# A change to a kernel

A Trainium2 kernel in Tile. Each change is traced through the code before it is run; then its result is given, and at the end why.

## The reference

~~~python
import numpy as np
import jax
import jax.numpy as jnp
def _softmax(x, axis=-1):
    return jax.nn.softmax(x, axis=axis)
def _gelu(x):
    return jax.nn.gelu(x, approximate=True)
def _silu(x):
    return jax.nn.silu(x)
def _sigmoid(x):
    return jax.nn.sigmoid(x)
def _layernorm(x, axis=-1, eps=1e-05):
    m = jnp.mean(x, axis=axis, keepdims=True)
    v = jnp.var(x, axis=axis, keepdims=True)
    return (x - m) / jnp.sqrt(v + eps)
def _scatter_add(tgt, idx, src, axis=0):
    return tgt.at[idx].add(src)
def _segment_sum(src, seg, n):
    return jax.ops.segment_sum(src, seg, n)
kernel_name = 'mk_gnn_resnorm_d1_gnn_r8_62d724'
def setup_inputs(seed: int=0):
    np.random.seed(seed)
    _w = jnp.asarray
    def _rec_inputs():
        import jax
        import jax.numpy as jnp
        _gk = jax.random.key(seed)
        x = -0.0003929 + 0.9999 * jax.random.normal(jax.random.fold_in(_gk, 1), (8192, 256), jnp.float32)
        src = jax.random.randint(jax.random.fold_in(_gk, 2), (131072,), 0, 8192, jnp.int32)
        dst = jax.random.randint(jax.random.fold_in(_gk, 3), (131072,), 0, 8192, jnp.int32)
        _o = jnp.argsort(dst, stable=True)
        src = src[_o]
        dst = dst[_o]
        edge_attr_64 = 8.74812e-05 + 1.00005 * jax.random.normal(jax.random.fold_in(_gk, 12), (131072, 64), jnp.float32)
        return (x, src, dst, edge_attr_64)
    x, src, dst, edge_attr_64 = _rec_inputs()
    def _L0_gnn_setup():
        import math
        import jax, jax.numpy as jnp
        import numpy as np
        N, C, E, ED, B, H = (8192, 256, 131072, 64, 256, 4)
        NPG = N // B
        BN_EPS = 1e-05
        def _bn(h, gamma, beta):
            return h * (gamma / jnp.sqrt(1.0 + BN_EPS)) + beta
        key = jax.random.key(seed)
        ks = jax.random.split(key, 16)
        g = lambda k, shape, fan: (jax.random.normal(k, shape) / np.sqrt(fan)).astype(jnp.float32)
        x = jax.random.normal(ks[0], (N, C), dtype=jnp.float32)
        edge_index = jax.random.randint(ks[1], (2, E), 0, N)
        edge_attr = jax.random.normal(ks[2], (E, ED), dtype=jnp.float32)
        batch = jnp.repeat(jnp.arange(B), NPG)
        return {'x': x, 'edge_attr': edge_attr, 'w_e': g(ks[3], (ED, C), ED), 'b_e': jnp.zeros((C,), jnp.float32), 'w1': g(ks[4], (C, C), C), 'b1': jnp.zeros((C,), jnp.float32), 'w2': g(ks[5], (C, C), C), 'b2': jnp.zeros((C,), jnp.float32), 'bn1_g': jnp.ones((C,), jnp.float32), 'bn1_b': jnp.zeros((C,), jnp.float32), 'in_w': g(ks[6], (3 * C, C), C), 'in_b': jnp.zeros((3 * C,), jnp.float32), 'out_w': g(ks[7], (C, C), C), 'out_b': jnp.zeros((C,), jnp.float32), 'bn2_g': jnp.ones((C,), jnp.float32), 'bn2_b': jnp.zeros((C,), jnp.float32), 'm_w1': g(ks[8], (C, 2 * C), C), 'm_b1': jnp.zeros((2 * C,), jnp.float32), 'm_w2': g(ks[9], (2 * C, C), 2 * C), 'm_b2': jnp.zeros((C,), jnp.float32), 'bn3_g': jnp.ones((C,), jnp.float32), 'bn3_b': jnp.zeros((C,), jnp.float32), 'edge_index': edge_index, 'batch': batch}
    _L0_gnn_all = _L0_gnn_setup()
    _L0_gnn_in = {k: v for k, v in _L0_gnn_all.items() if k in ('w_e', 'b_e', 'w1', 'b1', 'w2', 'b2', 'bn1_g', 'bn1_b', 'in_w', 'in_b', 'out_w', 'out_b', 'bn2_g', 'bn2_b', 'm_w1', 'm_b1', 'm_w2', 'm_b2', 'bn3_g', 'bn3_b')}
    del _L0_gnn_all
    return {'x': x, 'src': src, 'dst': dst, 'edge_attr_64': edge_attr_64, 'L0_gnn_w_e': _L0_gnn_in['w_e'], 'L0_gnn_b_e': _L0_gnn_in['b_e'], 'L0_gnn_w1': _L0_gnn_in['w1'], 'L0_gnn_b1': _L0_gnn_in['b1'], 'L0_gnn_w2': _L0_gnn_in['w2'], 'L0_gnn_b2': _L0_gnn_in['b2'], 'L0_gnn_bn1_g': _L0_gnn_in['bn1_g'], 'L0_gnn_bn1_b': _L0_gnn_in['bn1_b'], 'L0_gnn_in_w': _L0_gnn_in['in_w'], 'L0_gnn_in_b': _L0_gnn_in['in_b'], 'L0_gnn_out_w': _L0_gnn_in['out_w'], 'L0_gnn_out_b': _L0_gnn_in['out_b'], 'L0_gnn_bn2_g': _L0_gnn_in['bn2_g'], 'L0_gnn_bn2_b': _L0_gnn_in['bn2_b'], 'L0_gnn_m_w1': _L0_gnn_in['m_w1'], 'L0_gnn_m_b1': _L0_gnn_in['m_b1'], 'L0_gnn_m_w2': _L0_gnn_in['m_w2'], 'L0_gnn_m_b2': _L0_gnn_in['m_b2'], 'L0_gnn_bn3_g': _L0_gnn_in['bn3_g'], 'L0_gnn_bn3_b': _L0_gnn_in['bn3_b']}
def reference(x, src, dst, edge_attr_64, L0_gnn_w_e, L0_gnn_b_e, L0_gnn_w1, L0_gnn_b1, L0_gnn_w2, L0_gnn_b2, L0_gnn_bn1_g, L0_gnn_bn1_b, L0_gnn_in_w, L0_gnn_in_b, L0_gnn_out_w, L0_gnn_out_b, L0_gnn_bn2_g, L0_gnn_bn2_b, L0_gnn_m_w1, L0_gnn_m_b1, L0_gnn_m_w2, L0_gnn_m_b2, L0_gnn_bn3_g, L0_gnn_bn3_b):
    import jax
    import jax.numpy as jnp
    def _L0_gnn_ref(x, edge_attr, w_e, b_e, w1, b1, w2, b2, bn1_g, bn1_b, in_w, in_b, out_w, out_b, bn2_g, bn2_b, m_w1, m_b1, m_w2, m_b2, bn3_g, bn3_b, edge_index, batch):
        import math
        import jax, jax.numpy as jnp
        import numpy as np
        N, C, E, ED, B, H = (8192, 256, 131072, 64, 256, 4)
        NPG = N // B
        BN_EPS = 1e-05
        def _bn(h, gamma, beta):
            return h * (gamma / jnp.sqrt(1.0 + BN_EPS)) + beta
        src, dst = (edge_index[0], edge_index[1])
        ea = edge_attr @ w_e + b_e
        msg = jax.nn.relu(x[src] + ea)
        agg = jax.ops.segment_sum(msg, dst, num_segments=N)
        t = x + agg
        h_local = jax.nn.relu(t @ w1 + b1) @ w2 + b2
        h_local = _bn(h_local + x, bn1_g, bn1_b)
        hd = x.reshape(B, NPG, C)
        qkv = hd @ in_w.T + in_b
        q, k, v = jnp.split(qkv, 3, axis=-1)
        dh = C // H
        rs = lambda a: a.reshape(B, NPG, H, dh).transpose(0, 2, 1, 3)
        q, k, v = (rs(q), rs(k), rs(v))
        scores = jnp.einsum('bhqd,bhkd->bhqk', q, k) / np.sqrt(dh)
        attn = jax.nn.softmax(scores, axis=-1)
        o = jnp.einsum('bhqk,bhkd->bhqd', attn, v).transpose(0, 2, 1, 3).reshape(B, NPG, C)
        h_attn = (o @ out_w.T + out_b).reshape(N, C)
        h_attn = _bn(h_attn + x, bn2_g, bn2_b)
        out = h_local + h_attn
        out = out + (jax.nn.relu(out @ m_w1 + m_b1) @ m_w2 + m_b2)
        return _bn(out, bn3_g, bn3_b)
    edge_index = jnp.stack([src, dst])
    batch0 = jnp.zeros((8192,), jnp.int32)
    x = _layernorm(x + _L0_gnn_ref(x, edge_attr_64, L0_gnn_w_e, L0_gnn_b_e, L0_gnn_w1, L0_gnn_b1, L0_gnn_w2, L0_gnn_b2, L0_gnn_bn1_g, L0_gnn_bn1_b, L0_gnn_in_w, L0_gnn_in_b, L0_gnn_out_w, L0_gnn_out_b, L0_gnn_bn2_g, L0_gnn_bn2_b, L0_gnn_m_w1, L0_gnn_m_b1, L0_gnn_m_w2, L0_gnn_m_b2, L0_gnn_bn3_g, L0_gnn_bn3_b, edge_index, batch0), axis=-1)
    return x
_drawn_inputs = setup_inputs
def setup_inputs(seed=0):
    import zlib
    import numpy as np
    out = dict(_drawn_inputs(seed))
    spreads = {'L0_gnn_b_e': (0.0, 0.1),
     'L0_gnn_b1': (0.0, 0.724),
     'L0_gnn_b2': (0.0, 0.568),
     'L0_gnn_bn1_g': (1.0, 0.2),
     'L0_gnn_bn1_b': (0.0, 0.624),
     'L0_gnn_in_b': (0.0, 0.464),
     'L0_gnn_out_b': (0.0, 0.577),
     'L0_gnn_bn2_g': (1.0, 0.554),
     'L0_gnn_bn2_b': (0.0, 0.637),
     'L0_gnn_m_b1': (0.0, 0.8),
     'L0_gnn_m_b2': (0.0, 0.697),
     'L0_gnn_bn3_g': (1.0, 0.2),
     'L0_gnn_bn3_b': (0.0, 0.8)}
    factors = {}
    for name, (base, spread) in spreads.items():
        noise = np.random.default_rng([zlib.crc32(name.encode()), seed]).standard_normal(out[name].shape)
        drawn = base * np.exp(spread * noise) if base else spread * noise
        out[name] = jnp.asarray(drawn.astype(out[name].dtype))
    for name, factor in factors.items():
        out[name] = (out[name] * factor).astype(out[name].dtype)
    return out
~~~

## The kernel

This version passes the check below. Parts that the changes do not touch are left out, as marked.

~~~python
from contextlib import ExitStack
import concourse.bass as bass
import concourse.tile as tile
from concourse import mybir
from concourse.bass import ds
from concourse.masks import make_identity
from concourse._compat import with_exitstack
FP = mybir.dt.float32
I32 = mybir.dt.int32
AF = mybir.ActivationFunctionType
ALU = mybir.AluOpType
AX = mybir.AxisListType
PSUM = bass.MemoryType.PSUM
DRAM = bass.MemoryType.DRAM
PE = mybir.EngineType.PE
P = 128
N, C, E, ED, H, NPG = 8192, 256, 131072, 64, 4, 32
DH = C // H
KC = C // P
BE = 1024
NB = E // BE
NH = 4
WN = P // NH
TJ = BE // NH // P
TB = NH * TJ
QR = 32
EQ = P // QR
NPB = N // NB
WB = 160
WL = 48
CH = 512
NCH = N // CH
BPC = NB // NCH
TN = CH // P
GT = P // NPG
NX = 20
BUFS = 6
RUN = 3
FETCHED = [44, 54, 64, 76, 86, 98]
FROM = 26
ND = 2
NV = 24
TAIL = 104
SPLIT = 122
AGG_ROWS = N + 2 * P
AHEAD = 10.0
LATE = 12.0
TAIL_LATE = 9.9
STARTS = [4.8, 7.5, 13.2, 17.0, 20.5]
TE = 1
RS = 1.0 / (1.0 + 1e-5) ** 0.5
LN_EPS = 1e-5
REST = -1.0
PAUSE = -2.0
AFTER = -3.0
def slack(b):
    p = min(max(0.5, b / NB), (b + 1) / NB) if b < NB // 2 else max(min(0.5, (b + 1) / NB), b / NB)
    return min(WL, -8 * (-(2 + 2 * WL * (p * (1 - p)) ** 0.5) // 8))
SLACK = [int(slack(b)) for b in range(NB)]
def first_node(b):
    return b * NPB - SLACK[b]
def window(b):
    return NPB + 2 * SLACK[b]
VECS = ["b1", "b2", "bn1_g", "bn1_b", "in_b", "out_b", "bn2_g", "bn2_b", "m_b1", "m_b2", "bn3_g", "bn3_b"]
@with_exitstack
def gnn_kernel(ctx: ExitStack, tc: tile.TileContext, x, src, dst, edge_attr, w, out):
    nc = tc.nc
    const = ctx.enter_context(tc.tile_pool(name="const", bufs=1))
    dram = ctx.enter_context(tc.tile_pool(name="dram", bufs=1, space=DRAM))
    srcd = const.tile([P, ND * NH, TJ], I32, name="srcd")
    for b in range(ND):
        for m in range(EQ):
            (nc.sync, nc.scalar)[m % 2].dma_start(
                srcd[m * QR : (m + 1) * QR, b * NH : (b + 1) * NH, :],
                src[b * BE : (b + 1) * BE].rearrange("(g j r m) -> m r g j", j=TJ, r=QR, m=EQ)[m],
            )
    ident = const.tile([P, P], FP, name="ident")
    make_identity(nc, ident)
    iota_n = const.tile([P, WB], FP, name="iota_n")
    nc.gpsimd.iota(iota_n, pattern=[[1, WB]], base=0, channel_multiplier=0, allow_small_or_imprecise_dtypes=True)
    iota_p = const.tile([P, 1], FP, name="iota_p")
    nc.gpsimd.iota(iota_p, pattern=[[0, 1]], base=0, channel_multiplier=1, allow_small_or_imprecise_dtypes=True)
    eps_t = const.tile([P, 1], FP, name="eps_t")
    nc.vector.memset(eps_t, LN_EPS)
    sel = const.tile([P, P], FP, name="sel")
    nc.vector.memset(sel, 0.0)
    for h in range(2):
        nc.vector.memset(sel[h * ED : h * ED + 1, :], 1.0)
    xb = dram.tile([N, C], FP, name="xb")
    agg = dram.tile([AGG_ROWS, C], FP, name="agg")
    srci = const.tile([P, NB, TB], I32, name="srci")
    rel = const.tile([P, NB, TB], FP, name="rel")
    wrow = const.tile([P, NB], FP, name="wrow")
    width = const.tile([1, 1], I32, name="width")
    we = const.tile([P, C], FP, name="we")
    be = const.tile([P, C], FP, name="be")
    w1 = const.tile([P, KC, C], FP, name="w1")
    w2 = const.tile([P, KC, C], FP, name="w2")
    mw1 = const.tile([P, KC, 2 * C], FP, name="mw1")
    mw2 = const.tile([P, 2 * KC, C], FP, name="mw2")
    inT = const.tile([P, KC, 3 * C], FP, name="inT")
    outT = const.tile([P, KC, C], FP, name="outT")
    nrows = sum(w[v].shape[0] // P for v in VECS)
    vec = const.tile([P, nrows], FP, name="vec")
    col = {}
    r = 0
    for v in VECS:
# ... lines 108 to 110 left out
    def v_(name, i=0, n=1):
        return vec[:, col[name][0] + i : col[name][0] + i + n]
    bd = const.tile([P, TN, H, GT, NPG], FP, name="bd")
    s1 = const.tile([P, KC], FP, name="s1")
    s2 = const.tile([P, KC], FP, name="s2")
    s3 = const.tile([P, KC], FP, name="s3")
    s12 = const.tile([P, KC], FP, name="s12")
    cA = const.tile([P, KC], FP, name="cA")
    c3 = const.tile([P, KC], FP, name="c3")
    diag = const.tile([P, KC, P], FP, name="diag")
    c3row = const.tile([P, C], FP, name="c3row")
    fast = ExitStack()
    epool = fast.enter_context(tc.tile_pool(name="edge", bufs=1))
    npool = fast.enter_context(tc.tile_pool(name="node", bufs=1))
    pps = fast.enter_context(tc.tile_pool(name="fast_ps", bufs=1, space=PSUM))
    def bank():
        return pps.tile([P, CH], FP, name="at", tag="at", bufs=4)
    def bank2():
        return pps.tile([P, 2, CH], FP, name="pe", tag="pe", bufs=2)
    xs_of, fetches, marks, mark_at, setup = {}, [], [], [0.0, 0], [True]
    def mark(ps, ins):
        if marks and marks[-1][1] is ps.tensor:
            marks.pop()
        marks.append([mark_at[0], ps.tensor, ins])
    def matmul(ps, *args, **kw):
        mark(ps, nc.tensor.matmul(ps, *args, **kw).ins)
    def turn(ps, *args):
        ins = nc.tensor.transpose(ps, *args).ins
        if setup[0]:
            mark(ps, ins)
    def begin(t, spread=0.0):
        new = marks[mark_at[1] :]
        for i, m in enumerate(new):
            m[0] += spread * (i + 1) / len(new)
        mark_at[:] = [t, len(marks)]
    def hold_fetches():
        i = 0
        former = None
        for n, fetch in fetches:
            if former:
                tc.add_manual_dep(
                    fetch, former.name,
                    mybir.DependencyInfo(mybir.DependencyClass.NoSync, mybir.DependencyReason.DATA), reason="in order",
                )
            while i < len(marks) and marks[i][0] <= n * 1.254 - AHEAD:
                i += 1
            former = fetch
            if i:
                tc.add_manual_dep(
                    fetch, marks[i - 1][2].name,
                    mybir.DependencyInfo(mybir.DependencyClass.Sync, mybir.DependencyReason.DATA), reason="hold",
                )
    def gather(b):
        xs = epool.tile([P, NH, TJ, C], FP, name="xs", tag="xs", bufs=BUFS)
        for h in range(NH):
            for j in range(TJ):
                if b in FETCHED and h * TJ + j == TB - 1:
                    continue
                idx = srcd[:, b * NH + h, j : j + 1] if b < ND else srci[:, b, h * TJ + j : h * TJ + j + 1]
                fetches.append((
                    b * TB + h * TJ + j,
                    nc.gpsimd.indirect_dma_start(
                        out=xs[:, h, j, :],
                        out_offset=None,
                        in_=x if b < NX else xb[:, :],
                        in_offset=bass.IndirectOffsetOnAxis(ap=idx, axis=0),
                    ).ins,
                ))
        xs_of[b] = xs
    last_src = const.tile([P, P], I32, name="last_src")
    xf_of = {}
    def row_stream():
        for b in FETCHED:
            xf = xf_of[b] = epool.tile([P, C], FP, name="xf", tag="xf", bufs=2)
            for r in range(QR):
                _, rows = nc.values_load_multi_w_load_instructions(
                    last_src[b : b + 1, r * EQ : (r + 1) * EQ], engines=[mybir.EngineType.SP], min_val=0, max_val=N - 1,
                    skip_runtime_bounds_check_because="src holds rows of x, as for the gathers",
                )
                for m, row in enumerate(rows):
                    nc.sync.dma_start(xf[m * QR + r : m * QR + r + 1, :], xb[ds(row, 1), :])
                yield
    rows_to_come = row_stream()
    quota = [0]
    def fetch_rows(b):
        quota[0] += RUN if b >= FROM else 0
    def some_rows():
        if quota[0]:
            quota[0] -= 1
            next(rows_to_come, None)
    ea_of = {}
    def load_edges(b):
        ea = ea_of[b] = epool.tile([P, QR + NH * EQ * ED], FP, name="ea", tag="ea", bufs=4)
        for j in range(TJ):
            for i in range(ED // QR):
                p0, c0 = j * ED + i * QR, (1 - i) * QR
                nc.sync.dma_start(
                    ea[p0 : p0 + QR, c0 : c0 + NH * EQ * ED].rearrange("r (g d) -> r g d", g=NH),
                    edge_attr[b * BE : (b + 1) * BE, :].rearrange("(g j r m) d -> j r g (m d)", j=TJ, r=QR, m=EQ)[j],
                )
    gather(0)
    gather(1)
    eaT_of, spots = {}, []
    def between():
        for do in spots:
            do()
    def edge_transpose(b):
        ea = ea_of.pop(b)
        eaT = eaT_of[b] = epool.tile([P, NH * EQ, QR], FP, name="eaT", tag="eaT", bufs=2)
        nc.vector.transpose(eaT, ea[:, QR:].rearrange("p (g d) -> p g d", d=ED)[:, :, :QR])
    pe_of, msg_of, oh_of, pw_of, newest = {}, {}, {}, {}, {}
    def edge_products(b, pairs=range(0, NH, 2)):
        eaT = eaT_of[b].rearrange("p (h m) r -> p h (m r)", h=NH)
        for h in pairs:
            pe = bank2().rearrange("p i (u c) -> p i u c", u=2)
            half = [slice(i * ED, (i + 1) * ED) for i in range(2)]
            if b < NX:
                for i, rows in enumerate(half):
                    matmul(
                        pe[:, i], sel[rows, :], be[rows, None, :].to_broadcast([ED, 2, C]), start=True, stop=False, skip_group_check=True
                    )
            for u in range(2):
                for i, rows in enumerate(half):
                    matmul(
                        pe[:, i, u, :], eaT[rows, h + u], we[rows, :], start=(b >= NX), stop=True, skip_group_check=True
                    )
            pe_of[b, h] = pe
    loaded = [3]
    def next_edges(b):
        if b < NB:
            edge_transpose(b)
        ahead = 2 + (b >= 24) + (b >= 26)
        while loaded[0] < min(b + ahead, NB - 1):
            loaded[0] += 1
            load_edges(loaded[0])
        fetch_rows(b - 2)
    def edge_messages(b, pairs=range(0, NH, 2), of_pair=range(2)):
        xs = xs_of[b]
        if b not in msg_of:
            msg_of[b] = xs
        msg = msg_of[b]
        n = 2 if b < NB - 1 else 1
        for h in pairs:
            pe = pe_of[b, h]
            for u in of_pair[::n]:
                hs = slice(h + u, h + u + n)
                if h + u + n == NH and b in FETCHED:
                    for us, js, rows in (
                        (slice(0, 2), slice(0, TJ - 1), xs[:, h:]), (slice(0, 1), slice(TJ - 1, TJ), xs[:, h:]),
                        (slice(1, 2), slice(TJ - 1, TJ), xf_of[b]),
                    ):
                        rows = rows[:, None, None, :] if rows is xf_of[b] else rows[:, us, js].rearrange("p u i c -> p i u c")
                        nc.vector.tensor_add(
                            msg[:, h:][:, us, js].rearrange("p u i c -> p i u c"), pe[:, js, us, :], rows
                        )
                    nc.scalar.activation(msg[:, hs], msg[:, hs], AF.Relu)
                    continue
                for js in [slice(0, TJ)] if n == 2 or h + u < NH - 1 else [slice(j, j + 1) for j in range(TJ)]:
                    nc.vector.tensor_add(
                        msg[:, hs, js].rearrange("p u i c -> p i u c"), pe[:, js, u : u + n, :],
                        xs[:, hs, js].rearrange("p u i c -> p i u c"),
                    )
                    nc.scalar.activation(msg[:, hs, js], msg[:, hs, js], AF.Relu)
        between()
    def edge_hot(b):
        oh = oh_of[b] = epool.tile([P, TB, WN], FP, name="oh", tag="oh", bufs=2)
        for t0 in range(0, TB, TB // 2):
            ts = slice(t0, t0 + TB // 2)
            nc.vector.tensor_tensor(
                oh[:, ts],
                iota_n[:, None, :WN].to_broadcast([P, TB // 2, WN]),
                rel[:, b, ts, None].to_broadcast([P, TB // 2, WN]),
                ALU.is_equal,
            )
    def group_sums(pw, i, b, turns):
        for h, j in turns:
            matmul(
                pw[h * WN : (h + 1) * WN, i, :], oh_of[b][:, h * TJ + j, :], msg_of[b][:, h, j, :],
                start=(j == 0), stop=(j == TJ - 1), skip_group_check=True,
            )
    def some_sums(b, turns):
        if b not in pw_of:
            pw_of[b] = pps.tile([P, 2, C], FP, name="pw", tag="at", bufs=4)
        group_sums(pw_of[b], 0, b, turns)
    def pair_sums(i, blocks):
        if not i:
            pw_of[blocks[0]] = pps.tile([P, 2, C], FP, name="pw", tag="at", bufs=4)
        group_sums(pw_of[blocks[0]], i, blocks[i], [(h, j) for j in range(TJ) for h in range(NH)])
    def edge_sums(blocks):
        n = len(blocks)
        pw = pw_of.pop(blocks[0], None)
        if pw is None:
            pw = pps.tile([P, 2, C], FP, name="pw", tag="at", bufs=4)
            for i, b in enumerate(blocks):
                group_sums(pw, i, b, [(h, j) for j in range(TJ) for h in range(NH)])
        ws = epool.tile([P, 2, C], FP, name="ws", tag="ws", bufs=2)
        newest["ws"] = nc.scalar.copy(ws[:, :n], pw[:, :n]).ins
        oh2 = epool.tile([P, 2, WB], FP, name="oh2", tag="oh2")
        for i, b in enumerate(blocks):
            wn = window(b)
            nc.vector.tensor_scalar(oh2[:, i, :wn], iota_n[:, :wn], wrow[:, b : b + 1], None, ALU.is_equal)
        return blocks, ws, oh2
    def edge_place(blocks, ws, oh2):
        l2 = pps.tile([P, KC, C], FP, name="l2", tag="at", bufs=4)
        last = len(blocks) - 1
        n = first_node(blocks[0])
        for i, b in enumerate(blocks):
            at, wn = first_node(b) - n, window(b)
            for k in range(KC):
                matmul(
                    l2[:, k, at : at + wn], ws[:, i, k * P : (k + 1) * P], oh2[:, i, :wn],
                    start=(i == 0 and k == 0), stop=(i == last), skip_group_check=True,
                )
        end = max(first_node(b) + window(b) for b in blocks)
# ... lines 325 to 329 left out
    chunk = [{} for _ in range(NCH)]
    stated = [True]
    def load_nodes(n0, st, pool):
        xn = st["xn"] = pool.tile([P, TN, C], FP, name="xn", tag="xn", bufs=4)
        nc.sync.dma_start(xn, x[ds(n0, CH), :].rearrange("(t p) c -> p t c", p=P))
    with tc.tile_pool(name="setup", bufs=1) as sp:
        srci_r = npool.tile([P, BE], I32, name="srci_r", tag="y")
        nc.sync.dma_start(srci_r, src.rearrange("(s e) -> s e", s=NB))
        load_edges(0)
        dsti_r = npool.tile([P, BE], I32, name="dsti_r", tag="h1")
        for h in range(2):
            nc.sync.dma_start(we[h * ED : (h + 1) * ED, :], w["w_e"])
        load_edges(1)
        nc.sync.dma_start(be, w["b_e"][None, :].to_broadcast([P, C]))
        nc.sync.dma_start(dsti_r, dst.rearrange("(s e) -> s e", s=NB))
        nc.sync.dma_start(last_src, src.rearrange("(s e) -> s e", s=NB)[:, BE - P :])
        in_r = npool.tile([P, 3 * KC, C], FP, name="in_r", tag="m1")
        out_r = npool.tile([P, KC, C], FP, name="out_r", tag="vn")
        vec_r = npool.tile([nrows, P], FP, name="vec_r", tag="pr")
        for v in VECS:
            r, n = col[v]
            nc.sync.dma_start(vec_r[r : r + n, :], w[v].rearrange("(r p) -> r p", p=P))
        nc.sync.dma_start(in_r, w["in_w"].rearrange("(o p) c -> p o c", p=P))
        load_nodes(0, chunk[0], npool)
        nc.sync.dma_start(out_r, w["out_w"].rearrange("(o p) c -> p o c", p=P))
        load_nodes(CH, chunk[1], npool)
        srcf = npool.tile([P, NH * TJ, EQ, QR], FP, name="srcf", tag="zT")
        nc.vector.tensor_copy(srcf, srci_r.rearrange("s (t r m) -> s t m r", r=QR, m=EQ))
        for h in range(NH):
            ps = bank()[:, : TJ * NB].rearrange("p (j s) -> p j s", j=TJ)
            for j in range(TJ):
                nc.tensor.transpose(ps[:, j, :], srcf[:, h * TJ + j].rearrange("s m r -> s (m r)"), ident)
            nc.vector.tensor_copy(srci[:, :, h * TJ : (h + 1) * TJ].rearrange("p s j -> p j s"), ps)
        for b in range(2):
            edge_transpose(b)
            load_edges(b + 2)
        begin(STARTS[0])
        edge_products(0, (0,))
        begin(STARTS[1])
        edge_products(0, (2,))
        next_edges(2)
        edge_messages(0)
        nc.vector.memset(bd, 0.0)
        def turned(rows, cols, no):
            for o in range(0, no, 2):
                ps = bank().rearrange("p (k n) -> p k n", k=KC)
                for i in range(2):
                    for k in range(KC):
                        turn(ps[:, k, i * P : (i + 1) * P], rows[:, o + i, k * P : (k + 1) * P], ident)
                nc.scalar.copy(cols[:, :, o * P : (o + 2) * P], ps)
        begin(STARTS[2])
        turned(in_r, inT, 3 * KC)
# ... lines 382 to 384 left out
        for s, g in ((s1, "bn1_g"), (s2, "bn2_g"), (s3, "bn3_g")):
            nc.vector.tensor_scalar(s, v_(g, 0, KC), RS, None, ALU.mult)
        nc.vector.tensor_add(s12, s1, s2)
        t1 = sp.tile([P, KC], FP, name="t1")
        t2 = sp.tile([P, KC], FP, name="t2")
# ... lines 390 to 394 left out
        t3 = sp.tile([P, KC], FP, name="t3")
# ... lines 396 to 398 left out
        dstf = npool.tile([P, NH * TJ, EQ, QR], FP, name="dstf", tag="oT")
        nc.vector.tensor_copy(dstf, dsti_r.rearrange("s (t r m) -> s t m r", r=QR, m=EQ))
        dst3 = dstf.rearrange("s (h j) m r -> s h (j m r)", j=TJ)
        lo = sp.tile([P, NH], FP, name="lo")
        hi = sp.tile([P, NH], FP, name="hi")
# ... lines 404 to 408 left out
        for h in range(0, NH, 2):
            ps2 = bank2()
            for i in range(2):
                ps = ps2[:, i, : TJ * NB].rearrange("p (j s) -> p j s", j=TJ)
                for j in range(TJ):
                    turn(ps[:, j, :], dstf[:, (h + i) * TJ + j].rearrange("s m r -> s (m r)"), ident)
                nc.vector.tensor_copy(rel[:, :, (h + i) * TJ : (h + i + 1) * TJ].rearrange("p s j -> p j s"), ps)
        base = sp.tile([P, 1], FP, name="base")
        top = sp.tile([P, 1], FP, name="top")
        wide_by = sp.tile([P, 1], FP, name="wide_by")
        ups = [b for b in range(1, NB) if SLACK[b] != SLACK[b - 1]]
        assert all(abs(SLACK[b] - SLACK[b - 1]) == 8 for b in ups)
        fell = [b for b in ups if SLACK[b] < SLACK[b - 1]]
        nc.vector.tensor_scalar(wide_by, iota_p, float(ups[0]), None, ALU.is_ge)
        for b in ups[1:]:
            nc.vector.scalar_tensor_tensor(
                wide_by, iota_p, float(b), wide_by, op0=ALU.is_lt if b in fell else ALU.is_ge, op1=ALU.add
            )
        nc.vector.tensor_scalar(wide_by, wide_by, 8.0, float(SLACK[0] - 8 * len(fell)), ALU.mult, ALU.add)
        nc.vector.tensor_scalar(base, iota_p, float(NPB), wide_by, ALU.mult, ALU.subtract)
        nc.vector.tensor_scalar(top, iota_p, float(NPB), wide_by, ALU.mult, ALU.add)
        over = sp.tile([P, 3, NH], FP, name="over")
        nc.vector.tensor_sub(over[:, 0, :], hi, lo)
        nc.vector.tensor_scalar(over[:, 0, :], over[:, 0, :], float(WN - 1), None, ALU.subtract)
        nc.vector.tensor_scalar(lo, lo, base, None, ALU.subtract)
        nc.vector.tensor_scalar(over[:, 1, :], lo, -1.0, None, ALU.mult)
        nc.vector.tensor_scalar(over[:, 2, :], hi, top, float(NPB - 1), ALU.subtract, ALU.subtract)
        worst = sp.tile([P, 1], FP, name="worst")
        nc.vector.tensor_reduce(worst, over.rearrange("p a h -> p (a h)"), AX.X, ALU.max)
        lo2 = npool.tile([P, NH, WN], FP, name="lo2", tag="qk")
        nc.vector.tensor_copy(lo2, lo[:, :, None].to_broadcast([P, NH, WN]))
        iota_w = sp.tile([P, 1], FP, name="iota_w")
        nc.vector.tensor_copy(iota_w, iota_p)
        for h in range(1, NH):
            step = sp.tile([P, 1], FP, name="step", tag="step", bufs=2)
            nc.vector.tensor_scalar(step, iota_p, float(h * WN), float(-WN), ALU.is_ge, ALU.mult)
            nc.vector.tensor_add(iota_w, iota_w, step)
        ps = bank()[:, : 2 * NB].rearrange("p (i s) -> p i s", i=2)
        turn(ps[:, 0, :], lo2.rearrange("p h n -> p (h n)"), ident)
        turn(ps[:, 1, :], worst.to_broadcast([P, P]), ident)
        begin(STARTS[4])
        nc.vector.tensor_scalar(wrow, ps[:, 0, :], iota_w, None, ALU.add)
        widthf = sp.tile([1, 1], FP, name="widthf")
        nc.vector.tensor_reduce(widthf, ps[0:1, 1, :], AX.X, ALU.max)
        nc.vector.tensor_scalar(widthf, widthf, 0.0, None, ALU.max)
        nc.vector.tensor_copy(width, widthf)
    def attention_front(n0, st, pool, bank):
# ... lines 456 to 459 left out
        xT = st["xT"] = pool.tile([P, KC, CH], FP, name="xT", tag="xT", bufs=4)
        hA = st["hA"] = pool.tile([P, KC, CH], FP, name="hA", tag="hA", bufs=4)
# ... lines 462 to 470 left out
        qk = st["qk"] = pool.tile([P, 2 * KC, CH], FP, name="qk", tag="qk")
# ... lines 472 to 480 left out
    def attention_back(st, pool, bank, bank2):
        xT, hA, qk = st["xT"], st["hA"], st["qk"]
        vn = pool.tile([P, TN, C], FP, name="vn", tag="vn")
        for t0 in range(0, TN, 2):
            ps = bank()
            for t in range(t0, t0 + 2):
                for k in range(KC):
# ... lines 488 to 493 left out
                    )
            nc.vector.tensor_copy(vn[:, t0 : t0 + 2, :].rearrange("p t c -> p (t c)"), ps)
            st["v"] = t0 + 2 == TN
            yield 1.7
        pr = pool.tile([P, TN, H, NPG], FP, name="pr", tag="pr")
# ... lines 499 to 518 left out
        mx = pool.tile([P, TN * H], FP, name="mx", tag="mx")
# ... lines 520 to 525 left out
        sm = pool.tile([P, TN * H], FP, name="sm", tag="sm")
# ... lines 527 to 534 left out
        oT = pool.tile([P, KC, CH], FP, name="oT", tag="oT")
# ... lines 536 to 560 left out
    def dense(n0, st, pool, bank, a=0, z=CH, own=("h1", "m1", "zT", "y", "")):
# ... lines 562 to 564 left out
        whole, nt, part = w // P, len(tiles), w / CH
# ... lines 566 to 568 left out
        def layer(wt, nk, o, act):
            ps = bank()[:, :w]
            for k in range(nk):
                matmul(
                    ps, wt[:, k, o * P : (o + 1) * P], act[:, k, :], start=(k == 0), stop=(k == nk - 1)
                )
            return ps
        h1 = pool.tile([P, KC, w], FP, name="h1", tag=own[0])
# ... lines 577 to 584 left out
        m1 = pool.tile([P, 2 * KC, w], FP, name="m1", tag=own[1])
# ... lines 586 to 588 left out
        zT = pool.tile([P, KC, w], FP, name="zT", tag=own[2])
# ... lines 590 to 593 left out
        y = pool.tile([P, nt, C], FP, name="y", tag=own[3])
        st6 = pool.tile([P, TN, 6], FP, name="st", tag="st" + own[4])
        mv = pool.tile([P, TN, 2], FP, name="mv", tag="mv" + own[4])
# ... lines 597 to 614 left out
        rstd = pool.tile([P, TN], FP, name="rstd", tag="rstd" + own[4])
# ... lines 616 to 631 left out
    def dense_rows(n0, st, pool, bank, a, own=("h1", "m1", "zT", "y", ""), ahead=False):
# ... lines 633 to 635 left out
        y = pool.tile([P, C], FP, name="y", tag=own[3])
        st6 = pool.tile([P, 6], FP, name="st", tag="st" + own[4])
        mv = pool.tile([P, 2], FP, name="mv", tag="mv" + own[4])
        rstd = pool.tile([P, 1], FP, name="rstd", tag="rstd" + own[4])
        xc = pool.tile([P, C], FP, name="xc", tag=own[2])
        nc.vector.tensor_add(xc, st["xn"][:, a // P, :], c3row)
        def sum_of_x():
            ps = bank()[:, :C]
            nc.tensor.matmul(ps, ident, xc, start=True, stop=False, skip_group_check=True)
            return ps
        def layer(wt, nk, outs, act):
            ps = [bank()[:, :P] for _ in outs]
            for k in range(nk):
                for i, o in enumerate(outs):
                    nc.tensor.matmul(
                        ps[i], wt[:, k, o * P : (o + 1) * P], act[:, k, :], start=(k == 0), stop=(k == nk - 1)
                    )
            return zip(outs, ps)
        if ahead:
            out_ps = sum_of_x()
            yield 0.45
        h1 = pool.tile([P, KC, P], FP, name="h1", tag=own[0])
# ... lines 658 to 661 left out
        for o, ps in layer(w2, KC, range(KC), h1):
            newest["dense"] = nc.vector.scalar_tensor_tensor(
                hA[:, o, :], ps, s1[:, o : o + 1], hA[:, o, :], op0=ALU.mult, op1=ALU.add
            ).ins
        yield 0.9
        m1 = pool.tile([P, 2 * KC, P], FP, name="m1", tag=own[1])
        for o0 in range(0, 2 * KC, 2):
            for o, ps in layer(mw1, KC, range(o0, o0 + 2), hA):
                newest["relu"] = nc.scalar.activation(m1[:, o, :], ps, AF.Relu, bias=v_("m_b1", o)).ins
            yield 0.9
        if not ahead:
            out_ps = sum_of_x()
            yield 0.45
        for k in range(KC):
            nc.tensor.matmul(
                out_ps[:, k * P : (k + 1) * P], hA[:, k, :], diag[:, k, :], start=False, stop=False,
                skip_group_check=True,
            )
        yield 0.45
        for k in range(2 * KC):
            nc.tensor.matmul(
                out_ps, m1[:, k, :], mw2[:, k, :], start=False, stop=(k == 2 * KC - 1), skip_group_check=True
            )
            if k == KC - 1:
# ... lines 686 to 690 left out
        nc.vector.reciprocal(rstd, rstd)
        nc.vector.tensor_scalar(y, out_ps, mv[:, 0:1], rstd, ALU.subtract, ALU.mult)
        nc.sync.dma_start(out[ds(n0 + a, P), :], y)
        yield 0.0
    xp_of = {}
    steps = [[("m1", 0, 2), ("y", 2, 1)], [("h1", 3, 1), ("zT", 4, 1)], [("m1", 5, 2), ("y", 7, 1)],
             [("h1", 8, 1), ("zT", 9, 1)], [("m1", 10, 2), ("y", 12, 1)], [("h1", 13, 1), ("zT", 14, 1)],
             [("y", 15, 1)]]
    def rows(ap, c, n):
        return ap[c * CH : (c + n) * CH, :].rearrange("(p t) c -> p t c", p=P)
    def copy_load(i):
        for tag, c, n in steps[i] if i < len(steps) else []:
            xp = xp_of[c] = npool.tile([P, n * TN, C], FP, name="xp", tag=tag)
            nc.sync.dma_start(xp, rows(x, c, n))
    def copy_stream(i):
        for _, c, n in steps[i] if 0 <= i < len(steps) else []:
            xp = xp_of[c]
            for r in range(n * TN):
                nc.vector.tensor_add(xp[:, r, :], xp[:, r, :], be)
                if r == n * TN - 1:
                    nc.sync.dma_start(rows(xb, c, n), xp)
                    xp_of.pop(c)
                yield
    copying = [iter(())]
    def copy_some(n=1):
        for _ in range(n):
            next(copying[0], None)
    class Work:
        def __init__(self, n):
            self.streams = [[] for _ in range(n)]
            self.rest, self.turn, self.owed = [0] * n, 0, 0.0
            self.at, self.placed_at = [0.0] * n, 0.0
            self.after, self.told = [0] * n, 0
        def add(self, stream, ready, gen):
            self.streams[stream].append((ready, gen))
        def may(self, i):
            s = self.streams[i]
            return s and not self.rest[i] and self.told >= self.after[i] and s[0][0]()
        def run(self, us):
            self.owed += us
            n = len(self.streams)
            self.rest = [max(r - 1, 0) for r in self.rest]
            while self.owed > 0:
                turns = [i % n for i in range(self.turn, self.turn + n)]
# ... lines 735 to 740 left out
                elif t in (REST, PAUSE):
                    self.rest[i] = 2 if t == REST else 1
                elif t == AFTER:
                    self.after[i] = self.told + 1
# ... lines 745 to 757 left out
                        self.at[i] = max(self.at[i], self.placed_at)
                    elif d == REST:
                        self.at[i] = t + 6.0
                    elif d > 0:
                        t += d
                        self.at[i], self.turn = t + 0.5, (i + 1) % n
                        return t
            later = [a for a, q in zip(self.at, self.streams) if q and q[0][0]() and a > t]
            return min([until, *later])
        def finish(self):
            while any(self.streams):
                self.run(1e9)
    DENSE, FRONT, BACK, DENSE2 = range(4)
    work = Work(4)
    PER = 4.9
    PER_X = 4.2
    OTHER = ("vn", "qk", "oT", "pr", "o")
    placed = -1
    with tc.manual_schedule(engines={PE}):
        def last_of(c, z=CH):
            return max(b for b in range(NB) if first_node(b) < c * CH + z)
        def summed(c, z=CH):
            last = last_of(c, z)
            return lambda: placed >= last and chunk[c].get("done") and not xp_of and b > 2
        for c in range(NCH):
            st, before, same = chunk[c], chunk[c - 1], chunk[c - 4]
            front = attention_front(c * CH, st, npool, bank)
            if c < 2:
                next(front)
            work.add(
                FRONT,
                lambda c=c, b=before, s=same: (c < 1 or b.get("scores"))
                and (c < 4 or s.get("dense")),
                front,
            )
            work.add(BACK, lambda s=st: s.get("front"), attention_back(st, npool, bank, bank2))
            if c < NCH - 2:
                work.add(DENSE, summed(c), dense(c * CH, st, npool, bank))
        setup[0] = False
        def banks_of_last():
            one = bank2()
            yield one[:, 0]
            yield bank()
            yield bank()
            two = bank2()
            yield bank()
            yield two[:, 0]
            yield two[:, 1]
            yield one[:, 1]
            yield bank()
            yield bank()
# ... lines 809 to 812 left out
        ):
            own = [OTHER] if i == DENSE2 else []
            if c < NCH - 1:
                d = dense(c * CH, chunk[c], npool, bank, a, z, *own)
            elif z < CH:
                d = dense_rows(c * CH, chunk[c], npool, bank, a, *own)
            else:
                d = last_part = dense_rows(c * CH, chunk[c], npool, lambda: next(last_banks), a, ahead=True)
            ready = summed(c, z)
            if i == DENSE2:
                ready = lambda r=ready: r() and chunk[NCH - 1].get("done")
            work.add(i, ready, d)
        spots.append(copy_some)
        spots.append(some_rows)
        early = ExitStack()
        early.enter_context(tc.manual_schedule(engines={mybir.EngineType.DVE, mybir.EngineType.Activation}))
        sums, waiting = None, []
        b = 0
        while b < TAIL:
            if b == NV:
                early.close()
                stated[0] = False
            blocks, per = range(b, b + 2), 2 * (PER_X if b < NX else PER)
            begin(10.035 * b + max(LATE, min(22.0 + (b > 8) * 3, 46.0 - b)), 20.07 if b else 0.0)
            copying[0] = copy_stream(b // 2 - 1)
# ... lines 838 to 843 left out
            if b == 12:
                ps = bank()[:, : 2 * C].rearrange("p (i c) -> p i c", i=2)
                for i, cols in enumerate((s3, c3)):
                    for k in range(KC):
                        nc.tensor.transpose(
                            ps[:, i, k * P : (k + 1) * P], cols[:, k : k + 1].to_broadcast([P, P]), ident
                        )
                nc.vector.tensor_mul(mw2, mw2, ps[:, 0, None, :].to_broadcast([P, 2 * KC, C]))
                nc.vector.tensor_copy(c3row, ps[:, 1, :])
                for k in range(KC):
                    nc.vector.tensor_scalar(diag[:, k], ident, s3[:, k : k + 1], None, ALU.mult)
            if stated[0]:
                for h in range(0, NH, 2) if b else ():
# ... lines 857 to 908 left out
        half, summed_at, bank_free = {}, {}, t
        last_sums = [(h, j) for h in range(NH) for j in range(TJ)]
        work.at = [t] * len(work.streams)
        begin(0.0, 20.07)
        def onward(at):
            last = 0 if at[0] < SPLIT else NH - 1 if at is m and at[0] == NB - 1 else 1
            at[:] = [at[0] + 1, 0] if at[1] == last else [at[0], at[1] + 1]
# ... lines 916 to 987 left out
    with tc.If(wide > 0):
        with tc.tile_pool(name="gen", bufs=1) as pool, tc.tile_pool(name="gen_ps", bufs=1, space=PSUM) as ps_pool:
            iota_g = pool.tile([P, P], FP, name="iota_g")
            nc.vector.tensor_copy(iota_g, iota_n[:, :P])
            before = pool.tile([P, P], FP, name="before")
            nc.vector.tensor_scalar(before, iota_g, iota_p, None, ALU.is_lt)
            spare = pool.tile([P, 1], FP, name="spare")
            nc.vector.tensor_scalar(spare, iota_p, float(AGG_ROWS - P), None, ALU.add)
            zeros = pool.tile([P, C], FP, name="zeros")
# ... lines 997 to 1000 left out
            with tc.For_i(0, E, P * TE) as e0:
                ea = pool.tile([P, TE, ED], FP, name="gea")
                nc.sync.dma_start(ea, edge_attr[ds(e0, P * TE), :].rearrange("(p j) d -> p j d", j=TE))
                si = pool.tile([P, TE], I32, name="gsi")
                nc.sync.dma_start(si, src[ds(e0, P * TE)].rearrange("(p j) -> p j", j=TE))
                di = pool.tile([P, TE], I32, name="gdi")
                nc.sync.dma_start(di, dst[ds(e0, P * TE)].rearrange("(p j) -> p j", j=TE))
                df = pool.tile([P, TE], FP, name="gdf")
                nc.vector.tensor_copy(df, di)
                xs = pool.tile([P, TE, C], FP, name="gxs")
# ... lines 1011 to 1017 left out
                for j in range(TE):
                    tp = ps_pool.tile([ED, P], FP, name="gtp", bufs=1)
                    nc.tensor.transpose(tp, ea[:, j, :], ident)
                    et = pool.tile([ED, P], FP, name="get", bufs=2)
                    nc.scalar.copy(et, tp)
                    pe = ps_pool.tile([P, C], FP, name="gpe", bufs=2)
                    nc.tensor.matmul(pe, et, we[:ED, :], start=True, stop=True)
                    msg = pool.tile([P, C], FP, name="gmsg", bufs=2)
# ... lines 1026 to 1028 left out
                    pt = ps_pool.tile([P, P], FP, name="gpt", bufs=1)
                    nc.tensor.transpose(pt, d.to_broadcast([P, P]), ident)
                    same = pool.tile([P, P], FP, name="gsame", bufs=2)
                    nc.vector.tensor_scalar(same, pt, d, None, ALU.is_equal)
                    pw = ps_pool.tile([P, C], FP, name="gpw", bufs=2)
                    nc.tensor.matmul(pw, same, msg, start=True, stop=True)
                    ws = pool.tile([P, C], FP, name="gws", bufs=2)
                    nc.vector.tensor_copy(ws, pw)
                    dup = pool.tile([P, 4], FP, name="gdup", bufs=2)
                    scr = pool.tile([P, P], FP, name="gscr", bufs=2)
# ... lines 1039 to 1044 left out
                    wi = pool.tile([P, 1], I32, name="gwi", bufs=2)
# ... lines 1046 to 1053 left out
        with tc.tile_pool(name="gfin", bufs=1) as pool, tc.tile_pool(name="gfin_ps", bufs=1, space=PSUM) as ps_pool:
            def gbank():
                return ps_pool.tile([P, CH], FP, name="gat", tag="gat", bufs=4)
            def gbank2():
                return ps_pool.tile([P, 2, CH], FP, name="gat2", tag="gat2", bufs=2)
            with tc.For_i(0, N, CH) as n0:
# ... lines 1060 to 1064 left out
                tn = pool.tile([P, TN, C], FP, name="tn")
# ... lines 1066 to 1073 left out
_WEIGHTS = ["w_e", "b_e", "w1", "b1", "w2", "b2", "bn1_g", "bn1_b", "in_w", "in_b", "out_w", "out_b",
            "bn2_g", "bn2_b", "m_w1", "m_b1", "m_w2", "m_b2", "bn3_g", "bn3_b"]
_INS = ["x", "src", "dst", "edge_attr_64"] + [f"L0_gnn_{n}" for n in _WEIGHTS]
def kernel(**inputs):
# ... lines 1078 to 1082 left out
    for name in _INS:
        a = _np.ascontiguousarray(inputs[name])
        arrays[f"in_{name}_dram"] = a
        args[name] = nc.dram_tensor(
            f"in_{name}_dram", a.shape, mybir.dt.from_np(a.dtype), kind="ExternalInput"
        ).ap()
    out = nc.dram_tensor("out_0_dram", (N, C), FP, kind="ExternalOutput").ap()
# ... lines 1090 to 1097 left out
~~~

## The check

Each version is built for the chip and then run in the instruction-level simulator with its race detector on. The run must end, and the outputs must be finite and agree with the reference within bounds. A version can fail by a data race, a semaphore race, a deadlock, NaN or inf, wrong values, a read of memory that it has not written, or a refusal by the build. The simulator fills memory that was never written with NaN and refuses most reads of bytes that still belong to an earlier tile. Tile gives a tile its slot at its first write; tiles of one tag take their slots in the order in which the code first writes them, while other ready work may be reordered; a deadlock over slots is found when the kernel is built. The race detector takes semaphore waits and drains, with what follows from them, as order. Queue order serves between TensorE's matmuls and transposes, except in the row-tile case below; on another engine it does not order a compute instruction's write after an earlier compute instruction's read, whatever the distance. It also counts as data races, when nothing orders them, two engines on one PSUM bank and 32-partition quadrant, reads included; two matmuls from different row tiles of one tiling mode into one bank and quadrant; and two Pool instructions in which different Q7 cores both read or both write the same 16 partitions, the cores being counted from each operand's start partition. A wait on an engine's compute instruction covers its earlier compute instructions. Most reads of SBUF or PSUM bytes last written under another tensor's name are refused, padding included.

## Change 1, to the kernel above

~~~diff
--- before.py
+++ after.py
@@ -7,6 +7,7 @@
 from concourse._compat import with_exitstack
 FP = mybir.dt.float32
 I32 = mybir.dt.int32
+BF = mybir.dt.bfloat16
 AF = mybir.ActivationFunctionType
 ALU = mybir.AluOpType
 AX = mybir.AxisListType
@@ -40,6 +41,7 @@
 FROM = 26
 ND = 2
 NV = 24
+EARLY = 12
 TAIL = 104
 SPLIT = 122
 AGG_ROWS = N + 2 * P
@@ -82,14 +84,10 @@
     nc.gpsimd.iota(iota_p, pattern=[[0, 1]], base=0, channel_multiplier=1, allow_small_or_imprecise_dtypes=True)
     eps_t = const.tile([P, 1], FP, name="eps_t")
     nc.vector.memset(eps_t, LN_EPS)
-    sel = const.tile([P, P], FP, name="sel")
-    nc.vector.memset(sel, 0.0)
-    for h in range(2):
-        nc.vector.memset(sel[h * ED : h * ED + 1, :], 1.0)
     xb = dram.tile([N, C], FP, name="xb")
     agg = dram.tile([AGG_ROWS, C], FP, name="agg")
     srci = const.tile([P, NB, TB], I32, name="srci")
-    rel = const.tile([P, NB, TB], FP, name="rel")
+    rel = const.tile([P, NB, TB], BF, name="rel")
     wrow = const.tile([P, NB], FP, name="wrow")
     width = const.tile([1, 1], I32, name="width")
     we = const.tile([P, C], FP, name="we")
@@ -210,13 +208,31 @@
                 )
     gather(0)
     gather(1)
+    split = epool.tile([P, P + C], BF, name="split", tag="xf", bufs=2)
+    sel3, be3 = split[:, :P], split[:, P:]
+    def split_bias(pool):
+        row = pool.tile([P, 1], FP, name="row")
+        nc.vector.tensor_scalar(row, iota_p, float(ED), float(-ED), ALU.is_ge, ALU.mult)
+        nc.vector.tensor_add(row, row, iota_p)
+        first = pool.tile([P, 1], FP, name="first")
+        nc.vector.tensor_scalar(first, row, 3.0, None, ALU.is_lt)
+        nc.vector.tensor_copy(sel3, first.to_broadcast([P, P]))
+        rest = npool.tile([P, C], FP, name="rest", tag="oT")
+        part = npool.tile([P, C], BF, name="part", tag="vn")
+        less = pool.tile([P, 2], FP, name="less")
+        for i in range(2):
+            nc.vector.tensor_scalar(less[:, i : i + 1], row, float(i + 1), -1.0, ALU.is_ge, ALU.mult)
+        nc.vector.tensor_copy(part, be)
+        nc.vector.scalar_tensor_tensor(rest, part, less[:, 0:1], be, op0=ALU.mult, op1=ALU.add)
+        nc.vector.tensor_copy(part, rest)
+        nc.vector.scalar_tensor_tensor(be3, part, less[:, 1:2], rest, op0=ALU.mult, op1=ALU.add)
     eaT_of, spots = {}, []
     def between():
         for do in spots:
             do()
     def edge_transpose(b):
         ea = ea_of.pop(b)
-        eaT = eaT_of[b] = epool.tile([P, NH * EQ, QR], FP, name="eaT", tag="eaT", bufs=2)
+        eaT = eaT_of[b] = epool.tile([P, NH * EQ, QR], FP, name="eaT", tag="eaT", bufs=3)
         nc.vector.transpose(eaT, ea[:, QR:].rearrange("p (g d) -> p g d", d=ED)[:, :, :QR])
     pe_of, msg_of, oh_of, pw_of, newest = {}, {}, {}, {}, {}
     def edge_products(b, pairs=range(0, NH, 2)):
@@ -224,22 +240,24 @@
         for h in pairs:
             pe = bank2().rearrange("p i (u c) -> p i u c", u=2)
             half = [slice(i * ED, (i + 1) * ED) for i in range(2)]
+            for u in range(2):
+                for i, rows in enumerate(half):
+                    matmul(
+                        pe[:, i, u, :], eaT[rows, h + u], we[rows, :], start=(b >= NX or u == 0), stop=(b >= NX), skip_group_check=True
+                    )
             if b < NX:
                 for i, rows in enumerate(half):
                     matmul(
-                        pe[:, i], sel[rows, :], be[rows, None, :].to_broadcast([ED, 2, C]), start=True, stop=False, skip_group_check=True
-                    )
-            for u in range(2):
-                for i, rows in enumerate(half):
-                    matmul(
-                        pe[:, i, u, :], eaT[rows, h + u], we[rows, :], start=(b >= NX), stop=True, skip_group_check=True
+                        pe[:, i], sel3[rows, :], be3[rows, None, :].to_broadcast([ED, 2, C]), start=False, stop=True, skip_group_check=True
                     )
             pe_of[b, h] = pe
     loaded = [3]
     def next_edges(b):
-        if b < NB:
+        if b < EARLY:
             edge_transpose(b)
-        ahead = 2 + (b >= 24) + (b >= 26)
+        if EARLY - 1 <= b < NB - 1:
+            edge_transpose(b + 1)
+        ahead = 2 + (b >= EARLY) + (b >= 24) + (b >= 26)
         while loaded[0] < min(b + ahead, NB - 1):
             loaded[0] += 1
             load_edges(loaded[0])
@@ -363,6 +381,7 @@
         for b in range(2):
             edge_transpose(b)
             load_edges(b + 2)
+        split_bias(sp)
         begin(STARTS[0])
         edge_products(0, (0,))
         begin(STARTS[1])
~~~

### Trace

1. The hunks in order.
 - A new dtype name `BF`.
 - A constant `EARLY = 12`.
 - `sel` (512 B a partition) and its memsets go. `rel` goes from fp32 to bf16 (4096 to 2048 B).
 - A new tile `split` [P, 384] bf16 in `epool`, tag "xf". A function `split_bias` uses `rest` (npool "oT"), `part` (npool "vn"), and `row`, `first`, `less` in `sp`.
 - `eaT` goes from 2 to 3 bufs.
 - `edge_products`: the `we` matmuls come first, and the bias matmul comes last with bf16 operands.
 - `next_edges`: transposes run one block further ahead from b=11; `ahead` grows by one from b=12.
 - `split_bias(sp)` is called before `begin(STARTS[0])`.

2. `rel` in bf16. Its writer is `nc.vector.tensor_copy(rel[...], ps)` from fp32 PSUM into SBUF, so the rule on narrow PSUM writes is not touched. Its printed reader is `is_equal` against `iota_n[:, None, :WN]`, values 0 to 31. Does rounding create a false match? bf16 holds integers exactly to 256, and a larger value cannot round below 32. The subtraction of `lo` sits in lines 404 to 408, left out; the printed comparison only works with such relative values. VectorE converts each input on load, so a mixed fp32 and bf16 pair is legal.

3. Values of `split_bias`. `row` = -64*(p>=64) + p = p mod 64. `first` = 1 for row 0, 1, 2, so `sel3` has ones on three rows of each half and zeros elsewhere, and 1.0 is exact.
 `less[:,0]` = -1 for row>=1, and `less[:,1]` = -1 for row>=2. `part` = bf16(be) = hi.
 `rest` = be on row 0 and be-hi on the others. The second `part` = bf16(rest).
 `be3` on row 0: 0*part+be, rounded = hi. Row 1: rest = be-hi, rounded = mid. Row 2: (be-hi)-mid, rounded = low.
 Rows 3 to 63 hold finite leftovers that meet zeros in `sel3`. The sum hi+mid+low gives `be` to about fp32 accuracy. Every byte of `split` is written: `sel3` covers columns 0 to 127 and `be3` 128 to 383.

4. Who writes `be` before this? `nc.sync.dma_start(be, ...)` stands earlier in setup, and `iota_p` earlier still. `be` itself stays fp32 for `copy_stream`.

5. Does `part` on tag "vn" deadlock? No `bufs` is given and npool has `bufs=1`. `out_r` holds that slot from its DMA, and its reader comes after `split_bias` in the code (presumably in lines 396 to 398, left out). So the first `tensor_copy(part, be)` waits for `out_r` to be released, and `edge_products(0)` waits in turn for `be3`.
 Can the `out_r` transposes run first? Setup is outside `tc.manual_schedule(engines={PE})`, so ready work may pass. `turned` takes `bank()`, tag "at", with 4 slots. Earlier "at" tiles in the printed lines are the four `srci` ones, freed by DVE copies, and the three of `turned(in_r, inT, 3 * KC)`, freed by `nc.scalar.copy`. None reads `be3` or `pe`; `edge_products` uses the separate tag "pe". The printed lines therefore show no path from `out_r`'s readers back to `part`. The cost is a later first product.

6. `rest` on "oT": the next user is `dstf`, first written after `rest` in code. `rest` is freed once `be3` is made. `dstf` waits, and nothing in step 5's chain needs `dstf`. The third "pe" tile (`ps2` for `dstf`) needs `edge_messages(0)`, which needs `xs` of block 0. Its fetches are n=0 to 7, where n*1.254-10 is negative, so no mark holds them. Fetch 12 has threshold 5.05 and may wait on `edge_products(0, (0,))`, which itself needs no fetch. No cycle appears; `hold_fetches` is printed, while the place of its call is not.

7. `split` on tag "xf" with 2 bufs. Size is 768 B against 1024 B for `xf`. It is first written in setup, so it takes one slot, and the tile for block 44 takes the other. The tile for block 54 needs `split`'s slot. `split` is last read at b=19, while `fetch_rows(b - 2)` gives quota only from b=28, plus 32 steps before block 54's tile. The release depends on all readers, so that wait is met long before. Each `xf` row is rewritten: m*32+r covers 0 to 127.

8. PSUM bits in `edge_products`, b<20. `pe` has two banks; bank i is fed only by partitions 64i to 64i+63. So bank 0 sees row tile 0 and bank 1 sees row tile 64 only, and no two row tiles meet in a bank.
 Bank i: u=0 with start=True clears the bank's bits and sets columns 0 to 255. u=1 has start=False: bits 256 to 511 are clear, so it overwrites. The bias matmul has start=False over 512 columns with all bits set, so it adds. PE completes matmuls in program order, and Tile's queue order keeps the three in turn.
 For b>=20: start=True, stop=True each, as before.
 At b<20 the stop=True bias covers all columns, and `skip_group_check=True` is set throughout.

9. Operand legality: `sel3[rows]` [64,128] and `be3` [64,2,256] are both bf16 in SBUF, starting at byte 0 and byte 256; the output is fp32 with 512 columns, one bank. A zero step in the moving operand was already used. fp32 and bf16 matmuls both accumulate in fp32. Would a builder check on low precision object? The only bf16 vector results are elementwise, with no reduction or accumulator output. The Trainium skill does not say what the builder demands of a bf16 matmul, and a small risk stays.

10. `next_edges` by hand. Call 10: transpose 10, loaded becomes 12. Call 11: transposes 11 and 12 (12 is in `ea_of`), loaded 13. Call 12: transpose 13, ahead 3, loaded 15. Call 13: transpose 14, loaded 16. Call 24: transpose 25, loaded 28. Call 26: transpose 27, ahead 5, loaded 31, leaving 28, 29, 30, 31 in four `ea` slots. Call 126: transpose 127. Call 127: none. Each block is transposed once, after its load.

11. Slots of `eaT` under manual DVE order. From call 11, transpose b+1 takes the slot of b-2. Before the change, transpose b took the slot of b-2 at the same point. The PE wait at that position is thus the old one; at call 11 transpose 11 needs only the slot of 8. The load of b+5 needs transpose b+1, emitted just ahead of it. The call places in the loop are left out, but the relation holds wherever they are.

12. Space: `eaT` adds 16*32*4 = 2048 B; `sel` frees 512 and `rel` 2048. Net is -512 B, against three tiny setup tiles. Removal of `sel`: its only printed reader is replaced.

13. Same-engine hazards in `split_bias`: `part` is rewritten after `scalar_tensor_tensor` reads it. Tile tracks WAR and emits the waits, as for `lo` rewritten in place.

14. Weighing: no certain fault is found. The riskiest new access is `part` in the slot of `out_r`, closed by the unordered setup and by `turned` using only `bank()`. Second is the start=False at u=1, closed by the bank-wide clear at u=0. The forecast is that the version passes.

Verdict before the run: it passes the check (chance of passing: 86 in 100).

### Result

The version passed the check. It also gave the right result on a Trainium2 chip.

## Why change 1 passed

A near version gave wrong values:

~~~text
output 0 (8192, 256): relative error 7.736e-02 (under 2e-2 is asked for); farthest at (963, 26): -1.9562714099884033 for -0.058529287576675415
~~~

From that version to this one:

~~~diff
--- before.py
+++ after.py
@@ -42,4 +42,5 @@
 ND = 2
 NV = 24
+EARLY = 12
 TAIL = 104
 SPLIT = 122
@@ -87,5 +88,5 @@
     agg = dram.tile([AGG_ROWS, C], FP, name="agg")
     srci = const.tile([P, NB, TB], I32, name="srci")
-    rel = const.tile([P, NB, TB], FP, name="rel")
+    rel = const.tile([P, NB, TB], BF, name="rel")
     wrow = const.tile([P, NB], FP, name="wrow")
     width = const.tile([1, 1], I32, name="width")
@@ -232,5 +233,5 @@
     def edge_transpose(b):
         ea = ea_of.pop(b)
-        eaT = eaT_of[b] = epool.tile([P, NH * EQ, QR], FP, name="eaT", tag="eaT", bufs=2)
+        eaT = eaT_of[b] = epool.tile([P, NH * EQ, QR], FP, name="eaT", tag="eaT", bufs=3)
         nc.vector.transpose(eaT, ea[:, QR:].rearrange("p (g d) -> p g d", d=ED)[:, :, :QR])
     pe_of, msg_of, oh_of, pw_of, newest = {}, {}, {}, {}, {}
@@ -243,5 +244,5 @@
                 for i, rows in enumerate(half):
                     matmul(
-                        pe[:, i, u, :], eaT[rows, h + u], we[rows, :], start=True, stop=(b >= NX), skip_group_check=True
+                        pe[:, i, u, :], eaT[rows, h + u], we[rows, :], start=(b >= NX or u == 0), stop=(b >= NX), skip_group_check=True
                     )
             if b < NX:
@@ -253,7 +254,9 @@
     loaded = [3]
     def next_edges(b):
-        if b < NB:
+        if b < EARLY:
             edge_transpose(b)
-        ahead = 2 + (b >= 24) + (b >= 26)
+        if EARLY - 1 <= b < NB - 1:
+            edge_transpose(b + 1)
+        ahead = 2 + (b >= EARLY) + (b >= 24) + (b >= 26)
         while loaded[0] < min(b + ahead, NB - 1):
             loaded[0] += 1
@@ -787,5 +790,5 @@
     work = Work(4)
     PER = 4.9
-    PER_X = 5.4
+    PER_X = 4.2
     OTHER = ("vn", "qk", "oT", "pr", "o")
     placed = -1
~~~

The easiest place to break was the new order in `edge_products`. For b < 20 the bias matmul now comes last, with `start=False`, over all 512 columns of bank `pe[:, i]`. It adds only where the written bits are set, and the Trainium skill says a first-flag matmul clears those bits over the whole 2 KiB bank in the quadrants it writes. `start=(b >= NX or u == 0)` issues one clear per bank. u=1 finds clear bits in columns 256 to 511 and overwrites there, so both halves are set and the bias adds to both. Each bank is fed from one 64-row half only.

The near version had `start=True` for u=1 too. That cleared the bits of columns 0 to 255, so the bias overwrote the u=0 edge products there. Blocks 0 to 19 lost the edge term in half their edge groups (h + u = 0 and 2), and nothing read unwritten memory, so the values stayed finite. The message fits: node 963 lies at 963/64, about block 15, inside the affected range. The message names no instruction, so the tie is by derivation. From block 20 on no bias matmul follows, and `start=True` for both is harmless.

The trace in hindsight. The forecast was right. Step 8 decided it: one bank-wide clear at u=0, overwrite at u=1, then an add over 512 columns, exactly the point the near version gets wrong. Recounted and sound: the call sequence of step 10 (four `ea` tiles, 28 to 31, after call 26), the slot relation of step 11, the net -512 B of step 12 and the fetch threshold 5.05 of step 6. Steps 2 and 5 leaned on left-out lines (the subtraction of `lo`, the reader of `out_r`), and step 9 left the builder's stance on bf16 operands open. The pass settles that the build accepts them and that `part` in tag "vn" makes no slot cycle; the chip run gave right values too.

To carry over. When a matmul that covers a whole PSUM bank is moved from first to last in its group, check that only the first matmul into that bank and its quadrants keeps `start=True`. With `skip_group_check=True`, a later start on other columns clears the earlier columns' bits, and the closing add then overwrites them without an error.
